# A change to a kernel

A Trainium2 kernel in raw Bass. Each change is traced through the code before it is run; then its result is given, and at the end why.

## The inputs

From the reference program:

~~~python
kernel_name = 'mk_xattn_seq_d2_seqx_r2_f949a3'
~~~

The reference program's inputs, by name, type and shape:

~~~text
x: float32 [8, 100, 640]
ctx_2048: float32 [8, 722, 1024]
fside_S_0: float32 [100]
L0_xattn_Wq: float32 [640, 640]
L0_xattn_Wk: float32 [640, 1024]
L0_xattn_Wv: float32 [640, 1024]
L0_xattn_Wk_ip: float32 [640, 1024]
L0_xattn_Wv_ip: float32 [640, 1024]
L0_xattn_Wo: float32 [640, 640]
L0_xattn_bo: float32 [640]
L1_xattn_Wq: float32 [640, 640]
L1_xattn_Wk: float32 [1024, 640]
L1_xattn_Wv: float32 [1024, 640]
L1_xattn_Wk_ip: float32 [1024, 640]
L1_xattn_Wv_ip: float32 [1024, 640]
L1_xattn_Wout: float32 [640, 640]
L1_xattn_bout: float32 [640]
~~~

## The kernel

This version passes the check below. Parts that the changes do not touch are left out, as marked.

~~~python
from contextlib import ExitStack
import concourse.bass as bass
import numpy as np
from concourse import mybir
ALU = mybir.AluOpType
ACT = mybir.ActivationFunctionType
AX = mybir.AxisListType
F32 = mybir.dt.float32
F32R = mybir.dt.float32r
F16 = mybir.dt.float16
BF16 = mybir.dt.bfloat16
I32 = mybir.dt.int32
P = 128
B, S, C, CC = 8, 100, 640, 1024
TOK = 722
# ... lines 16 to 20 left out
G = H // HG
KT = CC // P
CT = C // P
# ... lines 24 to 40 left out
STEPS = B * G
QK = KT // 4
QW = QK * C
CH = KT * IP // 2
CB = 10400
ORDER = (0, 2, 1, 3)
# ... lines 47 to 58 left out
def xattn_pair_kernel(nc, ctx_d, text_d, x_d, w_d, wq_d, wo_d, bias_d, mask_d, const_d, sel_d, kd, qd, vd, cd, out_d):
    with ExitStack() as stack:
# ... lines 61 to 64 left out
        def sem(name):
            return stack.enter_context(nc.semaphore(name))
        w_hl = sb("w_hl", [P, 2, 2, KT, C], F16)
        cbuf = sb("cbuf", [P, 2, CB], F16)
        raw = sb("raw", [P, KT * TW], F32)
        t_hl = sb("t_hl", [P, 2, KT, TW], F16)
        qo = sb("qo", [P, CT, B * S], F32)
        extra = sb("extra", [P, CT * MT], F32)
        def c_part(b, m):
            return cbuf[:, b, m * KT * IP:(m + 1) * KT * IP].rearrange("p (k t) -> p k t", k=KT)
# ... lines 75 to 80 stand in the diff
        wo = (raw[:, 0:CT * C].rearrange("p (k n) -> p k n", k=CT), wq)
        x_raw = raw[:, CT * C:CT * (C + MT)].rearrange("p (c t) -> p c t", c=CT)
        xq = ((x_first, x_late), (x_first, x_raw))
# ... lines 84 to 114 left out
        bias = sb("bias", [P, LAYERS, CT], F32)
# ... lines 116 to 124 left out
        wparts = sb("wparts", [P, 2, 4], F32)
# ... lines 126 to 132 left out
        qs = sb("qs", [P, 6], F32)
        qparts = sb("qparts", [P, 2 * CT], F32)
# ... lines 135 to 146 left out
        pv = psum("pv", [P, 2, 512])
        const_in, ready, sel_in = sem("const_in"), sem("ready"), sem("sel_in")
        x_in, wq_in, wo_in = (sem("x_in0"), sem("x_in1")), sem("wq_in"), sem("wo_in")
# ... lines 150 to 156 stand in the diff
        ctx_low = (sem("ctx_low_even"), sem("ctx_low_odd"))
        c_out, c_load = (sem("c_out0"), sem("c_out1")), (sem("c_load0"), sem("c_load1"))
        bank_full, bank_free = (sem("bank_full0"), sem("bank_full1")), (sem("bank_free0"), sem("bank_free1"))
        kt_high, kt_low, kt_out = sem("kt_high"), sem("kt_low"), (sem("kt_out0"), sem("kt_out1"))
        vt_high, vt_low, vt_out = sem("vt_high"), sem("vt_low"), (sem("vt_out0"), sem("vt_out1"))
        tile_pads, odd_unit_ok, odd_at, odd_scaled, odd_placed = (sem("tile_pads"), sem("odd_unit_ok"), sem("odd_at"),
                                                                  sem("odd_scaled"), sem("odd_placed"))
        q_parts, q_chain, q_hi_ok, q_lo_ok, qw_out = (sem("q_parts"), sem("q_chain"), sem("q_hi_ok"), sem("q_lo_ok"),
                                                      sem("qw_out"))
        qp_in, kp_in, vt_in = ((sem(f"{n}0"), sem(f"{n}1")) for n in ("qp_in", "kp_in", "vt_in"))
        kthl_in = sem("kthl_in")
        row_full, row_free = sem("row_full"), sem("row_free")
        k_full, k_high, k_low, kw_out = sem("k_full"), sem("k_high"), sem("k_low"), sem("kw_out")
        v_full, v_high, v_low = sem("v_full"), sem("v_high"), sem("v_low")
        units_ok, scale_steps, row_scale, back_ok, zeroed, pads = (sem("units_ok"), sem("scale_steps"), sem("row_scale"),
                                                                   sem("back_ok"), sem("zeroed"), sem("pads"))
        probs, semq_ok, sem_ok, mxh_ok = sem("probs"), sem("semq_ok"), sem("sem_ok"), sem("mxh_ok")
        s_full, p_high, p_low = sem("s_full"), sem("p_high"), (sem("p_low_dve"), sem("p_low_pool"))
        pv_tile, pv_read, norm, o_sum = sem("pv_tile"), sem("pv_read"), sem("norm"), sem("o_sum")
        y_out = sem("y_out")
# ... lines 177 to 182 stand in the diff
        def on_pool(j):
            return j in POOL_LOW
# ... lines 185 to 190 left out
        first_use = []
        for l in range(LAYERS):
            first_use += [("out", l - 1, 0, c) for c in range(CT)] if l else []
# ... lines 194 to 201 stand in the diff
        def bank_ready(eng, *name):
            n = USE[name]
# ... lines 204 to 211 left out
            eng.wait_ge(bank_free[n % 2], n // 2 + 1)
        row_names = []
# ... lines 214 to 220 stand in the diff
                for g in range(G):
                    u = l * STEPS + i * G + g
                    ahead = l and i < B - 1
                    row_names += [("ctx", i + 1)] if l == 0 and g == 1 and i < B - 1 else []
                    row_names += [(("logit", "pT", "semq")[g - 2], i + 1)] if ahead and g >= 2 else []
                    row_names += [("oT", u - 1)] if u % STEPS else []
                    row_names += [("ti", i + 1)] if ahead and g == 3 else []
                    if u + 1 < (l + 1) * STEPS:
                        row_names += [("max", u + 1, h) for h in range(HG)] + [("shift", u + 1)]
        row_names.append(("oT", LAYERS * STEPS - 1))
        ROW = {name: n for n, name in enumerate(row_names)}
# ... lines 232 to 247 left out
        def _(sp):
# ... lines 249 to 258 left out
            def place_k(n):
                b, g = n // G % B, n % G
                sp.wait_ge(k_low, 2 * n + 2)
                sp.dma_start(kd[b, g, :, :, IPO:KW], khl).then_inc(kw_out, 16)
                sp.wait_ge(kw_out, 16 * (n + 1))
                need(sp, s_full, NT * (n - 1))
                for m, part in enumerate((0, 0, 1)):
                    sp.dma_start(kp[m * D:(m + 1) * D, n % 2],
                                 kd[b, g, :, part].rearrange("(h d) t -> d h t", h=HG)).then_inc(kp_in[n % 2], 16)
# ... lines 268 to 285 left out
            def store_half(r, m):
                split_done(sp, r)
                a, b = 2 * m * CH, 2 * (m + 1) * CH
                sp.dma_start(cd[r][:, a:b], cbuf[:, r % 2, a:b]).then_inc(c_out[r % 2], 16)
            def fetch_half(i, m):
                a, b = 2 * m * CH, 2 * (m + 1) * CH
                sp.wait_ge(c_out[i % 2], placed(i, 32))
                sp.wait_ge(v_full, 2 * (LAYERS - 1) * STEPS + 2 * G * (i - 1))
                sp.dma_start(cbuf[:, i % 2, a:b], cd[i][:, a:b]).then_inc(c_load[i % 2], 16)
            def bulk(l, i, g):
                if l == 0:
# ... lines 297 to 307 left out
                    if g == 2 and i == B - 1:
                        sp.wait_ge(c_out[0], 32 * B // 2)
                        sp.dma_start(wq, wq_d[1]).then_inc(wq_in, 16)
                else:
# ... lines 312 to 315 left out
                    if g == 4 and i == B - 2:
                        sp.wait_ge(v_full, 2 * (LAYERS * STEPS - G))
# ... lines 318 to 329 left out
            for l in range(LAYERS):
# ... lines 331 to 342 left out
                sp.wait_ge(vt_out[1], 16 * 2 * (l + 1))
                sp.dma_start(kp[IPO:P].rearrange("p b h t -> p (b h t)"), sel_d).then_inc(sel_in, 16)
# ... lines 345 to 357 stand in the diff
                        u = l * STEPS + i * G + g
                        if exists(u + 1, l):
# ... lines 360 to 367 left out
                        if exists(u + 2, l):
                            place_k(u + 2)
                        bulk(l, i, g)
            for half in range(2):
                for c in range(CT):
                    bank_done(sp, "out", 1, half, c)
                    sp.dma_start(out_d[half][:, c], xq[1][half][:, c, :]).then_inc(y_out, 16)
            sp.wait_ge(y_out, 16 * 2 * CT)
        @block.tensor
        def _(pe):
            def linear(weight, src, *name):
                _, _, half, c = name
                bank, full = bank_ready(pe, *name)
                for k in range(CT):
                    mm = nc.tensor.matmul(bank[:, 0:MT], weight[:, k, c * P:(c + 1) * P], src[:, k],
                                          start=(k == 0), stop=(k == CT - 1))
                mm.then_inc(full, 1)
            def q_tile(l, half, c):
                if c == 0:
                    pe.wait_ge(wq_in, 16 * (l + 1))
                    if l:
                        for t in range(CT):
                            bank_done(pe, "out", 0, half, t)
                    else:
                        pe.wait_ge(x_in[half], 16)
                linear(wq, xq[l][half], "q", l, half, c)
            def out_tile(l, half, c):
                if c == 0:
                    row_done(pe, "oT", (l + 1) * STEPS - 1 - (0 if half else STEPS // 2))
                    if half == 0:
                        pe.wait_ge(wo_in, 16 * (l + 1))
                        pe.wait_ge(v_low, 2 * (l + 1) * STEPS)
                linear(wo[l], qo[:, :, half * MT:(half + 1) * MT], "out", l, half, c)
# ... lines 401 to 410 left out
            def ip_weights(v, a, b):
                return [lambda k, m=m: w_hl[:, m, v, k, a:b] for m in range(2)]
# ... lines 413 to 420 left out
            def weight_turn(l, m):
                turn(ws, w_chain, 5 * (4 * l + m) + 1, "w", l, m)
            def kt_unit(l, g):
                if g == 0:
                    pe.wait_ge(w_low, 16 * l + 4)
                    if l == 0:
                        for s in t_low:
                            pe.wait_ge(s, KT // 2)
                for c in range(2):
                    bank, full = bank_ready(pe, "kt", l, g, c)
                    a = ODDS + c * 4 * TEXT
                    pairs(bank[:, 0:4 * TEXT], text_weights(0, g * P, (g + 1) * P), texts(a, a + 4 * TEXT)
                          ).then_inc(full, 1)
            def vt_unit(l, t):
                if t == 0:
                    pe.wait_ge(w_low, 16 * l + 8)
                for c in range(2):
                    bank, full = bank_ready(pe, "vt", l, t, c)
                    a = ODDS + t * P
                    b = min(a + P, TW)
                    pairs(bank[0:b - a, 0:C // 2], texts(a, b), text_weights(1, c * C // 2, (c + 1) * C // 2)
# ... lines 442 to 448 stand in the diff
                          ).then_inc(full, 1)
            def context_ready(r, k):
                if r < B:
                    pe.wait_ge(ctx_low[k % 2], r * (KT // 2) + k // 2 + 1)
                elif k == 0:
# ... lines 454 to 460 stand in the diff
                each = (lambda k: context_ready(r, k)) if g == 0 and c == 0 else None
                mm = pairs(banks[c][:, 0:w], ip_weights(0, g * P, (g + 1) * P), ips(r, a, a + w), ks, each)
                if half:
                    mm.then_inc(k_full, 1)
            def v_tile(n, t):
# ... lines 466 to 471 stand in the diff
                if t >= 4:
                    mm.then_inc(v_full, 1)
# ... lines 474 to 510 left out
            def weigh(u, j):
                low_done(pe, u, j)
                if j == 0:
                    pe.wait_ge(v_low, 2 * u + 2)
# ... lines 515 to 559 left out
            def window(l, i, g):
# ... lines 561 to 571 left out
                if l == 0 and g == 1 and i < B - 1:
                    turn(cs, ctx_chain, 5 * (i + 1) + 1, "ctx", i + 1)
# ... lines 574 to 605 left out
                if more2:
                    k_part(k, 0, 0)
# ... lines 608 to 611 left out
                if more2:
                    k_part(k, 0, 1)
                weigh(u, 4)
                max_scores(n, 2)
                if more2:
                    k_part(k, 1, 0)
# ... lines 618 to 621 left out
                if more2:
                    k_part(k, 1, 1)
# ... lines 624 to 631 left out
            for c in range(4):
                q_tile(0, 0, c)
# ... lines 634 to 664 stand in the diff
                    window(0, i, g)
            q_tile(1, 0, 0)
            o_turn(STEPS - 1)
            q_tile(1, 0, 1)
            weight_turn(1, 0)
            for c in range(2, CT):
                q_tile(1, 0, c)
            for c in range(CT):
                out_tile(0, 1, c)
            weight_turn(1, 1)
            for c in range(CT):
                q_tile(1, 1, c)
            weight_turn(1, 2)
            kt_unit(1, 0), kt_unit(1, 1), kt_unit(1, 2)
            weight_turn(1, 3)
            kt_unit(1, 3), kt_unit(1, 4)
            turn(qs, q_chain, 6, "q", 1)
            for t in range(TT):
                vt_unit(1, t)
            for c in range(2):
                bank_done(pe, "vt", 1, TT - 1, c)
            pe.wait_ge(w_low, 28)
            for c in range(2):
# ... lines 688 to 693 stand in the diff
            turn_probs(0)
            text_ip(0)
# ... lines 696 to 703 stand in the diff
                    window(1, i, g)
            o_turn(2 * STEPS - 1)
            for c in range(CT):
# ... lines 707 to 732 stand in the diff
                nc.scalar.activation(t_hl[:, 0, k, :], text_raw[:, k, :], ACT.Copy,
                                     scale=1.0 if k % 2 else ts[:, 4:5]).then_inc(t_high, 1)
            def split_context(r, k):
                if k % 2:
                    act.wait_ge(ctx_scaled, r * (KT // 2) + (k // 2 + 1))
                nc.scalar.activation(c_part(r % 2, 0)[:, k, :], ctx_raw[:, k, :], ACT.Copy,
                                     scale=1.0 if k % 2 else csb[:, r, 0:1]).then_inc(ctx_high, 1)
            def fetch_context(i):
                act.wait_ge(c_out[i % 2], placed(i, 32))
                act.dma_start(cbuf[:, i % 2, 0:2 * KT * IP], cd[i]).then_inc(c_load[i % 2], 32)
            def q_tile(l, half, c):
                bank, free = bank_filled(act, "q", l, half, c)
                nc.scalar.activation(qo[:, c, half * MT:(half + 1) * MT], bank[:, 0:MT], ACT.Copy).then_inc(free, 1)
            def q_split(r):
                act.wait_ge(q_chain, 5 * (r // B) + 5)
                need(act, qw_out, 16 * r)
                if r > B:
                    row_done(act, "logit", r - B - 1)
                nc.scalar.activation(qhl[:, 0, 0:G * S].rearrange("p (g q) -> p g q", g=G), q_rows(r),
                                     ACT.Copy, scale=qs[:, 4:5]).then_inc(q_hi_ok, 1)
            def kt_unit(l, g):
                n = G * l + g
                if g < 2:
                    act.wait_ge(tile_pads, l + 1)
                for c in range(2):
                    bank, _ = bank_filled(act, "kt", l, g, c)
                    if c == 0 and g >= 2:
                        act.wait_ge(kt_out[g % 2], 32 * (3 if g % 2 == 0 else 2) * l + 32 * (g // 2))
                    nc.scalar.activation(kt[g % 2][:, 0, 4 * c:4 * c + 4, 0:TEXT],
                                         bank[:, 0:4 * TEXT].rearrange("p (b t) -> p b t", b=4), ACT.Copy,
                                         scale=VSC).then_inc(kt_high, 1)
            def vt_unit(l, t):
                n = min(P, B * TEXT - t * P)
                for c in range(2):
                    bank, _ = bank_filled(act, "vt", l, t, c)
                    if c == 0 and t >= 2:
                        act.wait_ge(vt_out[t % 2], 16 * (3 if t % 2 == 0 else 2) * l + 16 * (t // 2))
                    nc.scalar.activation(vt[t % 2][0:n, c * H // 2:(c + 1) * H // 2, 0:D],
                                         bank[0:n, 0:C // 2].rearrange("p (h d) -> p h d", d=D), ACT.Copy,
                                         scale=VSC).then_inc(vt_high, 1)
            def odd_unit(l):
                act.wait_ge(odd_unit_ok, l + 1)
                need(act, odd_at, 16 * l * B)
                for c in range(2):
                    bank, free = bank_filled(act, "odd", l, 0, c)
                    nc.scalar.activation(odd_v[:, c * C // 2:(c + 1) * C // 2], bank[0:ODDS, 0:C // 2], ACT.Copy,
                                         scale=oinv[0:ODDS, :]).then_inc(free, 1)
            def k_unit(n, c):
                act.wait_ge(k_full, 2 * n + (c + 1))
                if c == 0:
                    need(act, kw_out, 16 * n)
                a, w = (0, N0) if c == 0 else (N0, N1)
                nc.scalar.activation(khl[:, 0, a:a + w], banks[c][:, 0:w], ACT.Copy, scale=VSC).then_inc(k_high, 1)
            def v_unit(n, c):
                act.wait_ge(v_full, 2 * n + (c + 1))
                if c == 0:
                    need(act, pv_tile, NT * (n - 1))
                    nc.scalar.activation(vst[:, n % 2, 2:6, :, 0:D].rearrange("p t h d -> p (t h) d"),
                                         bankA.rearrange("p (n d) -> p n d", d=D), ACT.Copy,
                                         scale=VSC).then_inc(v_high, 1)
                else:
                    nc.scalar.activation(vst[:, n % 2, 6, :, 0:D], bankB[:, 0:P].rearrange("p (n d) -> p n d", d=D),
                                         ACT.Copy, scale=VSC).then_inc(v_high, 1)
# ... lines 796 to 805 left out
            def o_turn(u):
                row_filled(act, "oT", u)
                i, g = u // G % B, u % G
                nc.scalar.activation(qo[:, g, i * S:(i + 1) * S], rows[:, 0, 0:S], ACT.Copy).then_inc(row_free, 1)
# ... lines 810 to 815 left out
            def semantic(i):
# ... lines 817 to 819 left out
                nc.scalar.activation(sem_hi[:, i % 2, IPO:KW], semq[i % 2], ACT.Copy).then_inc(sem_ok, 1)
            def window(l, i, g):
# ... lines 822 to 825 left out
                def split():
                    for k in splits:
                        split_context(r + 1, k)
                        break
                if u % STEPS and more:
                    k_unit(n, 1)
                exps(u, 0)
                if l == 0 and i < B - 1 and g == 1:
                    act.wait_ge(ctx_chain, 5 * (r + 1) + 5)
                    if r >= 1:
                        act.wait_ge(c_out[(r + 1) % 2], placed(r - 1, 32))
                    else:
                        act.wait_ge(w_low, 16)
# ... lines 839 to 856 left out
                split()
                if g == 1 and i < B - 1:
# ... lines 859 to 910 stand in the diff
            for c in range(CT):
# ... lines 912 to 917 stand in the diff
            fetch_context(1)
            kt_unit(1, 3), kt_unit(1, 4)
            for t in range(TT):
                vt_unit(1, t)
            for c in range(2):
                bank_done(act, "vt", 1, TT - 1, c)
            q_split(B)
            act.wait_ge(kt_out[0], 192)
# ... lines 926 to 936 stand in the diff
            o_turn(2 * STEPS - 1)
        @block.gpsimd
        def _(pool):
# ... lines 940 to 963 left out
            def split_text(k):
                pool.wait_ge(t_high, k + 1)
                nc.gpsimd.tensor_tensor(t_hl[:, 1, k, :], text_raw[:, k, :], t_hl[:, 0, k, :],
                                        ALU.subtract).then_inc(t_low[1], 1)
# ... lines 968 to 972 left out
            def split_context(r, k):
                pool.wait_ge(ctx_high, r * KT + (k + 1))
                nc.gpsimd.tensor_tensor(c_part(r % 2, 1)[:, k, :], ctx_raw[:, k, :], c_part(r % 2, 0)[:, k, :],
                                        ALU.subtract).then_inc(ctx_low[1], 1)
# ... lines 977 to 994 left out
            def window(l, i, g):
# ... lines 996 to 1001 left out
                if l == 0 and i < B - 1 and g in (1, 2):
                    a = 4 * (g - 1)
                    chores = iter((lambda: split_context(r + 1, a + 1), lambda: split_context(r + 1, a + 3)))
# ... lines 1005 to 1027 left out
            for k in range(1, KT, 2):
                split_text(k)
            for k in range(1, KT, 2):
                scale_context(0, k)
            for k in range(1, KT, 2):
                split_context(0, k)
            for l in range(LAYERS):
                if l:
                    row_filled(pool, "oT", STEPS - 1)
                    clear_tiles(l)
                    for c in range(CT):
# ... lines 1039 to 1050 left out
        def _(dve):
            def turned_max(ap, *name):
                row_filled(dve, *name)
                nc.vector.tensor_reduce(ap[:, 1:2], rows[:, 0, 0:P], AX.X, ALU.max).then_inc(row_free, 1)
                row_done(dve, *name)
            def scale_chain(ap, chain, base, s_out, inv_out, top=TOP):
# ... lines 1057 to 1059 left out
                                        ALU.bitwise_and).then_inc(chain, 1)
                dve.wait_ge(chain, base + 3)
                nc.vector.tensor_scalar(inv_out, ap[:, 3:4], 1.0 / top, None, ALU.mult).then_inc(chain, 1)
# ... lines 1063 to 1070 stand in the diff
                if l or m:
                    dve.wait_ge(w_chain, 5 * (4 * l + m))
                nc.vector.tensor_reduce(ws[:, 0:1], wparts[:, m % 2], AX.X, ALU.max).then_inc(w_chain, 1)
            def weight_scale(l, m):
                w = ORDER[m]
                turned_max(ws, "w", l, m)
                scale_chain(ws, w_chain, 5 * (4 * l + m), wscale[:, w:w + 1], winv[:, w:w + 1])
            def weight_low(l, n):
                m, a = n // 4, n % 4 * QK
# ... lines 1080 to 1086 stand in the diff
                for q in qs:
                    weight_part(l, 4 * m + q)
            def weight_lows(l, m, qs):
                for q in qs:
                    weight_low(l, 4 * m + q)
            def text_part(k):
                dve.wait_ge(text_in, 16)
                nc.vector.tensor_reduce(cparts[:, k:k + 1], text_raw[:, k, :], AX.X, ALU.max,
# ... lines 1095 to 1099 left out
            def context_part(r, k):
                dve.wait_ge(ctx_in[k // 4], r * 16 + 16)
                nc.vector.tensor_reduce(cparts[:, k:k + 1], ctx_raw[:, k, :], AX.X, ALU.max,
                                        apply_absolute_value=True).then_inc(ctx_parts, 1)
            def context_max(r):
                dve.wait_ge(ctx_parts, r * KT + KT)
                nc.vector.tensor_reduce(cs[:, 0:1], cparts[:], AX.X, ALU.max).then_inc(ctx_chain, 1)
            def context_scale(r):
                turned_max(cs, "ctx", r)
                scale_chain(cs, ctx_chain, 5 * r, csb[:, r, 0:1], csb[:, r, 1:2])
            def context_low(r, k):
                dve.wait_ge(ctx_high, r * KT + (k + 1))
                nc.vector.scalar_tensor_tensor(c_part(r % 2, 1)[:, k, :], ctx_raw[:, k, :], csb[:, r, 0:1],
                                               c_part(r % 2, 0)[:, k, :], ALU.mult, ALU.subtract).then_inc(ctx_low[0], 1)
            def kt_unit(l, g):
                for c in range(2):
                    n = 2 * (G * l + g) + c
                    dve.wait_ge(kt_high, n + 1)
                    bank, free = bank_filled(dve, "kt", l, g, c)
                    nc.vector.scalar_tensor_tensor(kt[g % 2][:, 1, 4 * c:4 * c + 4, 0:TEXT],
                                                   bank[:, 0:4 * TEXT].rearrange("p (b t) -> p b t", b=4), VSC,
                                                   kt[g % 2][:, 0, 4 * c:4 * c + 4, 0:TEXT], ALU.mult,
                                                   ALU.subtract).then_inc(free, 1)
                    bank_done(dve, "kt", l, g, c)
                    nc.vector.memset(sm[:, 3:4], 0.0).then_inc(kt_low, 1)
            def vt_unit(l, t):
                n = min(P, B * TEXT - t * P)
                for c in range(2):
                    dve.wait_ge(vt_high, 2 * (TT * l + t) + c + 1)
                    bank, free = bank_filled(dve, "vt", l, t, c)
                    hi, lo = (vt[t % 2][0:n, c * H // 2:(c + 1) * H // 2, m * D:(m + 1) * D] for m in range(2))
                    nc.vector.scalar_tensor_tensor(lo, bank[0:n, 0:C // 2].rearrange("p (h d) -> p h d", d=D), VSC, hi,
                                                   ALU.mult, ALU.subtract).then_inc(free, 1)
                    bank_done(dve, "vt", l, t, c)
                    nc.vector.memset(sm[:, 3:4], 0.0).then_inc(vt_low, 1)
            def out_tile(l, half, c):
                bank, free = bank_filled(dve, "out", l, half, c)
                x = xq[1][half]
                if l == 0:
                    dve.wait_ge(x_in[half], 32)
                nc.vector.scalar_tensor_tensor(x[:, c, :], bank[:, 0:MT], bias[:, l, c:c + 1], x[:, c, :],
                                               ALU.add, ALU.add).then_inc(free, 1)
            def q_part(l, half, c):
                bank_done(dve, "q", l, half, c)
                n = CT * half + c
                nc.vector.tensor_reduce(qparts[:, n:n + 1], qo[:, c, half * MT:(half + 1) * MT], AX.X, ALU.max,
                                        apply_absolute_value=True).then_inc(q_parts, 1)
            def q_max(l):
                dve.wait_ge(q_parts, 2 * CT * (l + 1))
                nc.vector.tensor_reduce(qs[:, 0:1], qparts[:], AX.X, ALU.max).then_inc(q_chain, 1)
            def q_scale(l):
                turned_max(qs, "q", l)
                scale_chain(qs, q_chain, 5 * l, qs[:, 4:5], qs[:, 5:6], TOPQ)
            def q_split(r):
                dve.wait_ge(q_hi_ok, r + 1)
                nc.vector.scalar_tensor_tensor(qhl[:, 1, 0:G * S].rearrange("p (g q) -> p g q", g=G), q_rows(r),
                                               qs[:, 4:5], qhl[:, 0, 0:G * S].rearrange("p (g q) -> p g q", g=G),
                                               ALU.mult, ALU.subtract).then_inc(q_lo_ok, 1)
# ... lines 1158 to 1186 left out
            def k_unit(n, c):
                dve.wait_ge(k_high, 2 * n + (c + 1))
                a, w = (0, N0) if c == 0 else (N0, N1)
                nc.vector.scalar_tensor_tensor(khl[:, 1, a:a + w], banks[c][:, 0:w], VSC, khl[:, 0, a:a + w],
                                               ALU.mult, ALU.subtract).then_inc(k_low, 1)
            def v_unit(n, c):
# ... lines 1193 to 1200 left out
                nc.vector.scalar_tensor_tensor(low, src.rearrange("p (n d) -> p n d", d=D), VSC, high,
                                               ALU.mult, ALU.subtract).then_inc(v_low, 1)
# ... lines 1203 to 1229 left out
            def normalise(u):
# ... lines 1231 to 1236 left out
                for b in range(2):
                    nc.vector.tensor_reduce(acc[:, b], out[:, b, :, 0:2 * D].rearrange("s h (m d) -> s h d m", m=2),
                                            AX.X, ALU.add).then_inc(pv_read if b else norm, 1)
# ... lines 1240 to 1249 left out
            def logits(i):
# ... lines 1251 to 1253 left out
                nc.vector.tensor_reduce(sm[:, 0:1], rows[0:S, 0, 0:TEXT], AX.X, ALU.max).then_inc(probs, 1)
# ... lines 1255 to 1257 left out
            def text_probs(i):
                base = 5 * i
                row_done(dve, "logit", i)
                nc.vector.tensor_reduce(sm[:, 2:3], pr[:, 0:TEXT], AX.X, ALU.add).then_inc(probs, 1)
# ... lines 1262 to 1283 left out
            def window(l, i, g):
# ... lines 1285 to 1340 left out
                if more:
# ... lines 1342 to 1344 left out
                    if more2:
                        k_unit(k, 0)
# ... lines 1347 to 1355 left out
                if l == 0 and i < B - 1 and g == 0:
                    context_max(i + 1)
                if g == 1 and i < B - 1:
                    q_split(r + 1)
# ... lines 1360 to 1369 left out
            weight_parts(0, 0, range(4))
            weight_max(0, 0)
            for k in range(KT):
                text_part(k)
            weight_scale(0, 0)
            dve.wait_ge(t_parts, KT)
            nc.vector.tensor_reduce(ts[:, 0:1], cparts[:], AX.X, ALU.max).then_inc(t_chain, 1)
            weight_lows(0, 0, range(4))
            turned_max(ts, "text")
# ... lines 1379 to 1425 stand in the diff
                    window(0, i, g)
            normalise(STEPS - 1)
            weight_parts(1, 0, range(4))
            weight_max(1, 0)
            weight_scale(1, 0)
            weight_lows(1, 0, range(4))
            weight_parts(1, 1, range(4))
            weight_max(1, 1)
            for c in range(CT):
                q_part(1, 0, c)
            for c in range(CT):
                out_tile(0, 1, c)
            weight_scale(1, 1)
            weight_lows(1, 1, range(4))
            weight_parts(1, 2, range(4))
            weight_max(1, 2)
            for c in range(CT):
                q_part(1, 1, c)
            q_max(1)
            weight_scale(1, 2)
            weight_lows(1, 2, range(4))
            kt_unit(1, 0)
            weight_parts(1, 3, range(4))
            weight_max(1, 3)
            kt_unit(1, 1), kt_unit(1, 2)
            weight_scale(1, 3)
            weight_lows(1, 3, range(4))
            kt_unit(1, 3), kt_unit(1, 4)
            q_scale(1)
            layer_scale(1)
            for t in range(TT):
                vt_unit(1, t)
            q_split(B)
# ... lines 1459 to 1471 stand in the diff
                    window(1, i, g)
            normalise(2 * STEPS - 1)
            for c in range(CT):
                out_tile(1, 1, c)
def kernel(x, ctx_2048, fside_S_0, L0_xattn_Wq, L0_xattn_Wk, L0_xattn_Wv, L0_xattn_Wk_ip, L0_xattn_Wv_ip,
# ... lines 1477 to 1483 left out
    ctx = np.asarray(ctx_2048).transpose(0, 2, 1).reshape(B, KT, P, TOK).transpose(0, 2, 1, 3)
    ip = ctx[:, :, :, TEXT:]
    odd = ip[:, :, :, 0:ODD].transpose(1, 2, 0, 3).reshape(P, KT, ODDS)
    text = ctx[:, :, :, 0:TEXT].transpose(1, 2, 0, 3).reshape(P, KT, B * TEXT)
    xs = np.asarray(x).reshape(2, MT, CT, P).transpose(0, 3, 2, 1)
# ... lines 1489 to 1493 left out
    arrays = {
        "ctx": ip.reshape(B, P, KT * IP),
# ... lines 1496 to 1498 left out
        "wq": np.stack([rows_first(np.asarray(L0_xattn_Wq).T), rows_first(L1_xattn_Wq)]).reshape(LAYERS, P, CT, C),
        "wo": np.stack([rows_first(np.asarray(L0_xattn_Wo).T), rows_first(L1_xattn_Wout)]).reshape(LAYERS, P, CT, C),
        "bias": np.stack([np.asarray(b).reshape(CT, P).T for b in (L0_xattn_bo, L1_xattn_bout)], axis=1),
# ... lines 1502 to 1512 left out
    out = nc.dram_tensor("out_dram", (2, P, CT, MT), F32, kind="ExternalOutput").ap()
# ... lines 1514 to 1516 left out
~~~

## The check

Each version is built for the chip and then run in the instruction-level simulator with its race detector on. The run must end, and the outputs must be finite and agree with the reference within bounds. A version can fail by a data race, a semaphore race, a deadlock, NaN or inf, wrong values, a read of memory that it has not written, or a refusal by the build. The simulator fills memory that was never written with NaN and refuses most reads of bytes that still belong to an earlier tile.

## Change 1, to the kernel above

~~~diff
--- before.py
+++ after.py
@@ -75,6 +75,8 @@
         ctx_raw = raw[:, 0:KT * IP].rearrange("p (k t) -> p k t", k=KT)
         text_raw = raw[:, :].rearrange("p (k t) -> p k t", k=KT)
         slots = [cbuf[:, 1, 2 * n * QW:2 * (n + 1) * QW].bitcast(F32) for n in range(4)]
+        halves = [w_hl[:, m, 1].rearrange("p k c -> p (k c)").bitcast(F32) for m in range(2)]
+        slots += [halves[n // 2][:, n % 2 * QW:(n % 2 + 1) * QW] for n in range(4)]
         wq = cbuf[:, 0, 0:2 * CT * C].bitcast(F32).rearrange("p (k n) -> p k n", k=CT)
         x_late = cbuf[:, 0, 2 * CT * C:2 * CT * (C + MT)].bitcast(F32).rearrange("p (c t) -> p c t", c=CT)
         x_first = extra[:, :].rearrange("p (c t) -> p c t", c=CT)
@@ -150,7 +152,7 @@
         text_in, t_parts, t_chain, t_high, t_scaled = (sem("text_in"), sem("t_parts"), sem("t_chain"), sem("t_high"),
                                                        sem("t_scaled"))
         t_low = (sem("t_low_even"), sem("t_low_odd"))
-        w_in = [sem(f"w_in{n}") for n in range(4)]
+        w_in = [sem(f"w_in{n}") for n in range(8)]
         w_parts, w_chain, w_high, w_low = sem("w_parts"), sem("w_chain"), sem("w_high"), sem("w_low")
         ctx_in, ctx_parts, ctx_chain, ctx_high, ctx_scaled = ((sem("ctx_in0"), sem("ctx_in1")), sem("ctx_parts"), sem("ctx_chain"),
                                                               sem("ctx_high"), sem("ctx_scaled"))
@@ -177,6 +179,10 @@
         def need(eng, s, n):
             if n > 0:
                 eng.wait_ge(s, n)
+        def slot(m, q):
+            return 4 * (m == 1) + q
+        def landed(l, m):
+            return 16 * (l + 1 if m == 1 else 3 * l + (1, 0, 2, 3)[m])
         def split_done(eng, r):
             for s in ctx_low:
                 eng.wait_ge(s, (r + 1) * KT // 2)
@@ -194,8 +200,8 @@
             first_use += [("q", l, 0, c) for c in range(CT)]
             if l:
                 first_use += [("out", l - 1, 1, c) for c in range(CT)] + [("q", l, 1, c) for c in range(CT)]
+            first_use += [] if l else [("q", l, 1, c) for c in range(CT)]
             first_use += [("kt", l, g, c) for g in range(G) for c in range(2)]
-            first_use += [] if l else [("q", l, 1, c) for c in range(CT)]
             first_use += [("vt", l, t, c) for t in range(TT) for c in range(2)] + [("odd", l, 0, c) for c in range(2)]
         first_use += [("out", LAYERS - 1, half, c) for half in range(2) for c in range(CT)]
         USE = {name: n for n, name in enumerate(first_use)}
@@ -214,7 +220,7 @@
         for l in range(LAYERS):
             row_names += [("oT", STEPS - 1)] if l else []
             row_names += [("w", l, 0)] + ([] if l else [("text",)]) + [("w", l, 1), ("w", l, 2)]
-            row_names += [("w", l, 3), ("q", l)] if l else [("ctx", 0), ("w", l, 3), ("q", l)]
+            row_names += [("w", l, 3), ("q", l)] if l else [("ctx", 0), ("q", l), ("w", l, 3)]
             row_names += [(n, 0) for n in ("logit", "pT", "ti", "semq")] if l else []
             row_names += [("max", l * STEPS, h) for h in range(HG)] + [("shift", l * STEPS)]
             for i in range(B):
@@ -345,13 +351,12 @@
                 if l:
                     place_kt(0)
                 place_q(l * B)
-                place_k(l * STEPS)
+                place_k(l * STEPS), place_k(l * STEPS + 1)
                 sp.wait_ge(pads, l + 1)
                 place_vt(l * STEPS)
                 for c in range(2):
                     bank_done(sp, "odd", l, 0, c)
                 place_odd(l * B)
-                place_k(l * STEPS + 1)
                 for i in range(B):
                     r = l * B + i
                     for g in range(G):
@@ -442,7 +447,7 @@
                           ).then_inc(full, 1)
             def odd_unit(l):
                 pe.wait_ge(w_low, 16 * (l + 1))
-                pe.wait_ge(k_low, 2 * l * STEPS + 2)
+                pe.wait_ge(k_low, 2 * l * STEPS + 4)
                 for c in range(2):
                     bank, full = bank_ready(pe, "odd", l, 0, c)
                     pairs(bank[:, 0:C // 2], texts(0, P), ip_weights(1, c * C // 2, (c + 1) * C // 2)
@@ -454,7 +459,9 @@
                     pe.wait_ge(c_load[r % 2], placed(r % B, 32))
             def k_part(n, c, half):
                 r, g = n // G, n % G
-                if half == 0:
+                if half == 0 and n % STEPS == 1:
+                    pe.wait_ge(k_low, 2 * (n - 1) + c + 1)
+                elif half == 0:
                     need(pe, v_low, 2 * (n - 1) + c + 1 if n % STEPS else 0)
                 a, w = (0, N0) if c == 0 else (N0, N1)
                 ks = range(half * KT // 2, (half + 1) * KT // 2)
@@ -466,6 +473,8 @@
                 r, g, c = n // G, n % G, int(t == 5)
                 if t in (1, 5):
                     pe.wait_ge(k_low, 2 * n + c + 1)
+                    if n % STEPS == 1:
+                        pe.wait_ge(v_low, 2 * (n - 1) + c + 1)
                 at = (t - 1) % 4 * P
                 a = ODD + (t - 1) * P
                 mm = pairs(banks[c][:, at:at + P], ips(r, a, a + P), ip_weights(1, g * P, (g + 1) * P))
@@ -634,31 +643,31 @@
             weight_turn(0, 0)
             q_tile(0, 0, 4)
             turn(ts, t_chain, 1, "text")
-            kt_unit(0, 0), kt_unit(0, 1)
+            for c in range(CT):
+                q_tile(0, 1, c)
+            kt_unit(0, 0)
             weight_turn(0, 1)
-            kt_unit(0, 2), kt_unit(0, 3), kt_unit(0, 4)
-            q_tile(0, 1, 0), q_tile(0, 1, 1)
+            for g in range(1, G):
+                kt_unit(0, g)
             weight_turn(0, 2)
-            q_tile(0, 1, 2), q_tile(0, 1, 3), q_tile(0, 1, 4)
-            vt_unit(0, 0)
+            vt_unit(0, 0), vt_unit(0, 1)
             turn(cs, ctx_chain, 1, "ctx", 0)
-            vt_unit(0, 1), vt_unit(0, 2)
-            weight_turn(0, 3)
-            vt_unit(0, 3)
+            vt_unit(0, 2)
             turn(qs, q_chain, 1, "q", 0)
-            vt_unit(0, 4)
+            vt_unit(0, 3), vt_unit(0, 4)
             for c in range(2):
                 bank_done(pe, "vt", 0, TT - 1, c)
             pe.wait_ge(w_low, 12)
             for c in range(2):
                 k_part(0, c, 0), k_part(0, c, 1)
+            weight_turn(0, 3)
+            for c in range(2):
+                k_part(1, c, 0), k_part(1, c, 1)
             odd_unit(0)
             for c in range(2):
                 bank_done(pe, "odd", 0, 0, c)
             for t in range(1, NT):
                 v_tile(0, t)
-            for c in range(2):
-                k_part(1, c, 0), k_part(1, c, 1)
             first_step(0)
             for i in range(B):
                 for g in range(G):
@@ -688,6 +697,8 @@
                 k_part(STEPS, c, 0), k_part(STEPS, c, 1)
             pe.wait_ge(pads, 2)
             logits(0)
+            for c in range(2):
+                k_part(STEPS + 1, c, 0), k_part(STEPS + 1, c, 1)
             odd_unit(1)
             for c in range(2):
                 bank_done(pe, "odd", 1, 0, c)
@@ -696,8 +707,6 @@
             for t in range(1, NT):
                 v_tile(STEPS, t)
             semantic(0)
-            for c in range(2):
-                k_part(STEPS + 1, c, 0), k_part(STEPS + 1, c, 1)
             first_step(1)
             for i in range(B):
                 for g in range(G):
@@ -707,26 +716,26 @@
                 out_tile(1, 1, c)
         @block.scalar
         def _(act):
-            def load_quarter(l, n):
-                if l or n >= 4:
-                    if n >= 4:
-                        act.wait_ge(w_low, 16 * l + n - 3)
-                    else:
-                        act.wait_ge(v_full, 2 * STEPS)
-                        act.wait_ge(c_out[1], 32 * B // 2)
-                w, q = ORDER[n // 4], n % 4
-                act.dma_start(slots[n % 4], w_d[l * 4 + w][:, q * QW:(q + 1) * QW]).then_inc(w_in[n % 4], 16)
-            def split_weight(l, m):
+            def load_quarter(l, m, q):
+                if m >= 2:
+                    act.wait_ge(w_low, 16 * l + (0, 0, 0, 8)[m] + q + 1)
+                elif l:
+                    act.wait_ge(v_full, 2 * STEPS)
+                    act.wait_ge(c_out[1], 32 * B // 2)
+                act.dma_start(slots[slot(m, q)], w_d[l * 4 + ORDER[m]][:, q * QW:(q + 1) * QW]
+                              ).then_inc(w_in[slot(m, q)], 16)
+            def split_weight(l, m, qs=range(4)):
                 act.wait_ge(w_chain, 5 * (4 * l + m) + 5)
-                for q in range(4):
+                if m == 3:
+                    act.wait_ge(w_low, 16 * l + 8)
+                for q in qs:
                     a = q * QK
                     out = tw[:, 0, m] if m < 2 else w_hl[:, 0, m - 2]
-                    nc.scalar.activation(out[:, a:a + QK, :].rearrange("p k c -> p (k c)"), slots[q], ACT.Copy,
+                    nc.scalar.activation(out[:, a:a + QK, :].rearrange("p k c -> p (k c)"), slots[slot(m, q)], ACT.Copy,
                                          scale=wscale[:, ORDER[m]:ORDER[m] + 1]).then_inc(w_high, 1)
-                    if q and m < 3:
-                        load_quarter(l, 4 * m + 3 + q)
-                if m < 3:
-                    load_quarter(l, 4 * m + 7)
+            def load_weight(l, m):
+                for q in range(4):
+                    load_quarter(l, m, q)
             def split_text(k):
                 if k % 2:
                     act.wait_ge(t_scaled, k // 2 + 1)
@@ -859,52 +868,63 @@
                     q_split(r + 1)
                 if more2:
                     k_unit(k, 0)
-            for q in range(4):
-                load_quarter(0, q)
+            load_weight(0, 0), load_weight(0, 1)
             for c in range(4):
                 q_tile(0, 0, c)
             split_weight(0, 0)
             q_tile(0, 0, 4)
             act.wait_ge(t_chain, 5)
-            for k in range(KT):
+            for k in range(0, KT, 2):
                 split_text(k)
-            kt_unit(0, 0), kt_unit(0, 1), kt_unit(0, 2)
-            split_weight(0, 1)
+            q_tile(0, 1, 0)
+            load_weight(0, 2)
+            for k in range(1, KT, 2):
+                split_text(k)
+            for c in range(1, CT):
+                q_tile(0, 1, c)
+            kt_unit(0, 0), kt_unit(0, 1)
+            split_weight(0, 1, (0, 1))
+            kt_unit(0, 2)
+            split_weight(0, 1, (2, 3))
             kt_unit(0, 3), kt_unit(0, 4)
-            q_tile(0, 1, 0), q_tile(0, 1, 1)
-            q_tile(0, 1, 2), q_tile(0, 1, 3), q_tile(0, 1, 4)
-            split_weight(0, 2)
             vt_unit(0, 0)
+            split_weight(0, 2, (0, 1))
+            vt_unit(0, 1)
+            split_weight(0, 2, (2, 3))
+            load_weight(0, 3)
             act.wait_ge(ctx_chain, 5)
-            for k in range(KT):
+            vt_unit(0, 2)
+            for k in range(4):
                 split_context(0, k)
-            vt_unit(0, 1), vt_unit(0, 2), vt_unit(0, 3)
-            split_weight(0, 3)
+            vt_unit(0, 3)
+            for k in range(4, KT):
+                split_context(0, k)
+            vt_unit(0, 4)
             for h in range(2):
                 split_done(act, 0)
                 act.dma_start(raw[:, h * CH:(h + 1) * CH], ctx_d[1][:, h * CH:(h + 1) * CH]).then_inc(ctx_in[h], 16)
-            vt_unit(0, 4)
             for c in range(2):
                 bank_done(act, "vt", 0, TT - 1, c)
             q_split(0)
             act.wait_ge(kt_out[0], 96)
             act.wait_ge(vt_out[0], 48)
             k_unit(0, 0), k_unit(0, 1)
+            split_weight(0, 3)
+            k_unit(1, 0), k_unit(1, 1)
             odd_unit(0)
             act.wait_ge(pads, 1)
             v_unit(0, 0), v_unit(0, 1)
-            k_unit(1, 0), k_unit(1, 1)
             for i in range(B):
                 for g in range(G):
                     if i == B - 1 and g == G - 1:
-                        for q in range(4):
-                            load_quarter(1, q)
+                        load_weight(1, 0), load_weight(1, 1)
                     window(0, i, g)
             q_tile(1, 0, 0)
             o_turn(STEPS - 1)
             q_tile(1, 0, 1)
             row_filled(act, "oT", STEPS - 1)
             split_weight(1, 0)
+            load_weight(1, 2)
             for c in range(2, CT):
                 q_tile(1, 0, c)
             split_weight(1, 1)
@@ -912,6 +932,7 @@
                 q_tile(1, 1, c)
             fetch_context(0)
             split_weight(1, 2)
+            load_weight(1, 3)
             kt_unit(1, 0), kt_unit(1, 1), kt_unit(1, 2)
             split_weight(1, 3)
             act.wait_ge(w_low, 32)
@@ -926,11 +947,11 @@
             act.wait_ge(vt_out[0], 96)
             k_unit(STEPS, 0), k_unit(STEPS, 1)
             logits(0)
+            k_unit(STEPS + 1, 0), k_unit(STEPS + 1, 1)
             odd_unit(1)
             act.wait_ge(pads, 2)
             v_unit(STEPS, 0), v_unit(STEPS, 1)
             semantic(0)
-            k_unit(STEPS + 1, 0), k_unit(STEPS + 1, 1)
             for i in range(B):
                 for g in range(G):
                     window(1, i, g)
@@ -1063,8 +1084,9 @@
                 dve.wait_ge(chain, base + 4)
                 nc.vector.reciprocal(s_out, inv_out).then_inc(chain, 1)
             def weight_part(l, n):
-                dve.wait_ge(w_in[n % 4], 16 * (4 * l + n // 4 + 1))
-                nc.vector.tensor_reduce(wparts[:, n // 4 % 2, n % 4:n % 4 + 1], slots[n % 4], AX.X, ALU.max,
+                m, q = n // 4, n % 4
+                dve.wait_ge(w_in[slot(m, q)], landed(l, m))
+                nc.vector.tensor_reduce(wparts[:, m % 2, q:q + 1], slots[slot(m, q)], AX.X, ALU.max,
                                         apply_absolute_value=True).then_inc(w_parts, 1)
             def weight_max(l, m):
                 dve.wait_ge(w_parts, 16 * l + 4 * m + 4)
@@ -1080,7 +1102,7 @@
                 w = ORDER[m]
                 dve.wait_ge(w_high, 16 * l + n + 1)
                 dst = [tw[:, p, m] if m < 2 else w_hl[:, p, m - 2] for p in range(2)]
-                nc.vector.scalar_tensor_tensor(dst[1][:, a:a + QK, :].rearrange("p k c -> p (k c)"), slots[n % 4],
+                nc.vector.scalar_tensor_tensor(dst[1][:, a:a + QK, :].rearrange("p k c -> p (k c)"), slots[slot(m, n % 4)],
                                                wscale[:, w:w + 1], dst[0][:, a:a + QK, :].rearrange("p k c -> p (k c)"),
                                                ALU.mult, ALU.subtract).then_inc(w_low, 1)
             def weight_parts(l, m, qs):
@@ -1379,47 +1401,52 @@
             scale_chain(ts, t_chain, 0, ts[:, 4:5], ts[:, 5:6])
             for k in range(0, KT, 2):
                 text_low(k)
-            weight_parts(0, 1, range(2))
-            kt_unit(0, 0)
-            weight_parts(0, 1, range(2, 4))
+            weight_parts(0, 1, range(4))
             weight_max(0, 1)
-            kt_unit(0, 1)
-            weight_scale(0, 1)
-            kt_unit(0, 2)
-            weight_lows(0, 1, range(4))
-            kt_unit(0, 3)
             for c in range(CT):
                 q_part(0, 0, c)
-            kt_unit(0, 4)
-            weight_parts(0, 2, range(4))
+            kt_unit(0, 0)
+            weight_scale(0, 1)
+            kt_unit(0, 1)
+            weight_lows(0, 1, (0, 1))
+            weight_parts(0, 2, (0, 1))
+            kt_unit(0, 2)
+            weight_lows(0, 1, (2, 3))
+            weight_parts(0, 2, (2, 3))
+            kt_unit(0, 3)
             weight_max(0, 2)
-            weight_scale(0, 2)
-            for k in range(KT):
-                context_part(0, k)
-            context_max(0)
-            weight_lows(0, 2, range(4))
-            vt_unit(0, 0)
-            context_scale(0)
-            weight_parts(0, 3, range(4))
-            weight_max(0, 3)
-            for k in range(0, KT, 2):
-                context_low(0, k)
-            vt_unit(0, 1)
             for c in range(CT):
                 q_part(0, 1, c)
             q_max(0)
+            kt_unit(0, 4)
+            weight_scale(0, 2)
+            for k in range(4):
+                context_part(0, k)
+            vt_unit(0, 0)
+            weight_lows(0, 2, (0, 1))
+            for k in range(4, KT):
+                context_part(0, k)
+            context_max(0)
+            vt_unit(0, 1)
+            context_scale(0)
+            weight_lows(0, 2, (2, 3))
             vt_unit(0, 2)
+            q_scale(0)
+            context_low(0, 0), context_low(0, 2)
+            vt_unit(0, 3)
+            context_low(0, 4), context_low(0, 6)
+            weight_parts(0, 3, (0, 1))
+            vt_unit(0, 4)
+            weight_parts(0, 3, (2, 3))
+            weight_max(0, 3)
+            q_split(0)
+            k_unit(0, 0), k_unit(0, 1)
             weight_scale(0, 3)
-            vt_unit(0, 3)
-            q_scale(0)
             weight_lows(0, 3, range(4))
-            vt_unit(0, 4)
+            k_unit(1, 0), k_unit(1, 1)
             layer_scale(0)
-            q_split(0)
             new_scale(0)
-            k_unit(0, 0), k_unit(0, 1)
             v_unit(0, 0), v_unit(0, 1)
-            k_unit(1, 0), k_unit(1, 1)
             first_step(0)
             for i in range(B):
                 for g in range(G):
@@ -1459,13 +1486,13 @@
             new_scale(B)
             k_unit(STEPS, 0), k_unit(STEPS, 1)
             logits(0)
+            k_unit(STEPS + 1, 0), k_unit(STEPS + 1, 1)
             text_probs(0)
             probs_put(0)
             text_ip(0)
             v_unit(STEPS, 0), v_unit(STEPS, 1)
             semantic(0)
             semantic_low(0)
-            k_unit(STEPS + 1, 0), k_unit(STEPS + 1, 1)
             first_step(1)
             for i in range(B):
                 for g in range(G):
~~~

### Trace

1. The diff in order.
- `halves` makes four extra F32 slots inside `w_hl[:, m, 1]`; `slots` grows from 4 to 8.
- `w_in` grows to 8 semaphores.
- `slot` and `landed` are new index helpers.
- `first_use` moves the layer-0 `("q",0,1,c)` uses ahead of `kt`.
- `row_names` puts `("q",0)` before `("w",0,3)`.
- SP issues `place_k(l*STEPS+1)` before `place_vt` and `place_odd`.
- `odd_unit` waits `k_low` at +4; `k_part` and `v_tile` get a case for `n % STEPS == 1`.
- PE prologues are reordered in both layers.
- ACT gets new `load_quarter`, `split_weight` and `load_weight`. Its prologue is reordered, with `split_text` run over even k first and odd k later.
- DVE `weight_part` and `weight_low` use `slot`, and both prologues are reordered.
- No Pool line changes.

2. Slot shapes. `w_hl` is `[P, 2, 2, KT, C]` in F16, with KT=8 and C=640. `w_hl[:, m, 1]` holds 5120 F16, which is 2560 F32. QW = 2*640 = 1280, so each half holds two quarters: slots 4,5 in half 0 and slots 6,7 in half 1. The growth in bytes is zero. The DMA target is SBUF and the scale source is F32, as for the old slots. This is legal.

3. Is a slot in `w_hl[:, :, 1]` overwritten while weight m=1 is still being read? Only m=3 writes that area: `out = ... w_hl[:, 0, m - 2]` on ACT, and `dst[1]` on DVE. ACT first runs `act.wait_ge(w_low, 16 * l + 8)`, which covers the eight lows of m=0 and m=1. The DVE writes follow `w_high` of m=3. In layer 1, `load_weight(1, 1)` follows `act.wait_ge(v_full, 2 * STEPS)`, after the last layer-0 v tile has read the old contents. Closed.

4. `w_in` counts. Slots 0 to 3 receive m=0, 2, 3: values 16, 32, 48 in layer 0 and 64, 80, 96 in layer 1. `landed` gives 3*l + 1, 2, 3 times 16, the same numbers. Slots 4 to 7 receive m=1 once a layer: 16, then 32. Reload of m=2 quarter q waits `w_low >= 16l+q+1`, the low of m=0 quarter q. Reload of m=3 waits `16l+8+q+1`, the low of m=2 quarter q. No two DMAs are in flight on one semaphore, because the DVE low that gates a reload already followed the full earlier count.

5. Bank uses in layer 0: q half 0 has n=0..4, q half 1 has 5..9, kt 10..19, vt 20..29, odd 30,31. PE runs q(0,1) before `kt_unit(0, 0)`, and ACT runs its q tiles before its kt units. DVE runs kt then vt. The orders agree.

6. Rows: PE turns w0, text, w1, w2, ctx, q, w3. DVE takes `weight_scale(0,0)`, text, w1, w2, `context_scale(0)`, `q_scale(0)`, `weight_scale(0,3)`. This agrees with `row_names`.

7. k banks. `k_part(1,c,0)` waits `k_low >= c+1`, so the scores of k unit 0 are evacuated from `banks[c]`. `odd_unit(0)` waits `k_low >= 4`, so both k units are out before odd uses them. `v_tile(0,...)` follows odd's `bank_done`. `v_tile(1,1)` and `v_tile(1,5)` wait `v_low >= 1` and `>= 2`. In layer 1, n=41 waits `v_low >= 81` and `82`. Closed by these waits.

8. Can SP deadlock with the earlier `place_k(1)`? It waits `k_low >= 4`. ACT `k_unit(1,0)` waits `kw_out >= 16`, given by `place_k(0)`, which SP issues first. DVE reaches `k_unit(1,·)` after `weight_scale(0,3)`, whose row PE turns after `k_part(0)`. None of these printed steps waits on `place_vt` or `place_odd`. For n=41, `need(sp, s_full, NT*40)` asks only for layer-0 scores. No cycle is seen.

9. Text split. ACT now runs `for k in range(0, KT, 2): split_text(k)`, then `q_tile(0, 1, 0)`, `load_weight(0, 2)`, then `for k in range(1, KT, 2): split_text(k)`. Each `activation` writes `t_hl[:, 0, k, :]` and adds 1 to `t_high`. The increments therefore stand for k = 0, 2, 4, 6, 1, 3, 5, 7 at counts 1 to 8. Do the consumers still count that way?

10. Pool's consumer is printed and unchanged: `pool.wait_ge(t_high, k + 1)`, then a `tensor_tensor` that reads `t_hl[:, 0, k, :]`, run for k = 1, 3, 5, 7.
- k=1: waits 2, met when ACT has done k=0 and k=2. The data is written at count 5.
- k=3: waits 4, met after k=6. The data comes at count 6.
- k=5: waits 6, met after k=3. The data comes at count 7.
- k=7: waits 8, correct.
Before the change the counts matched k+1 exactly. Three of four reads are now unordered with their writes.

11. Does another wait rescue k=1? `t_scaled` runs from the scaling of odd k to ACT, so it orders the raw data before ACT's write, not ACT's write before Pool's read. The printed Pool loop has only the `t_high` wait. The code before that loop is left out, but it was written for in-order counts, and the printed lines give it no later `t_high` condition. The Trainium skill's overview says engines are independent and that unsynchronised access to the same memory is a real hazard. ACT additionally passes `q_tile(0,1,0)` and the `w_low` waits of `load_weight(0,2)` between count 4 and count 5, which widens the gap.

12. DVE `text_low(k)` for even k has its wait left out. If it counts k+1, then k=0, 2, 4, 6 wait 1, 3, 5, 7, which is late but safe: even k=6 is at count 4. No deadlock follows, since ACT's odd splits need only `t_scaled`, q(0,1,0) and `w_low >= 4`, which DVE produced before `turned_max(ts, "text")`.

13. Context split keeps the order k = 0..7 on ACT, in 0..3 and 4..7, so Pool's `r * KT + (k + 1)` still matches. It overwrites `wq` and `x_late` in `cbuf[:, 0]`, but ACT's q tiles of half 1 have passed `bank_filled`, so those matmuls are done. Closed.

14. Weighing. The slots, banks, rows and semaphore totals hold. The one fault is the `t_high` count against the even-first order: Pool may read `t_hl[:, 0, 1, :]` while ACT has not written it, with nothing to order the two. If timing is kind the values can be right, but the pair is unordered on every schedule, and the race detector is on. The same fault could show as a read of unwritten bytes if Pool arrives early. A data race on `t_hl` in the layer-0 prologue is the expected first failure.

Verdict before the run: it fails with a data race (chance of passing: 5 in 100).

### Result

The version failed with a data race.

~~~text
RaceCondition: Single-core race (core 0)
READ(raw) without proper synchronization with prior op WRITE(raw) which is Pool instruction #14, but this READ is only synchronized with Pool instructions through #8.
Prior Instruction I-31013 :  PL TensorTensor wait:S[t_chain]>=5 out=[dt.float32@raw_set+656:[[5248, 128], [1, 656]]] in=[dt.float32@raw_set+656:[[5248, 128], [1, 656]], dt.float32@ts_set+4:[[6, 128], [0, 656]]] op=AluOpType.mult  update:S[t_scaled]++1
Current Instruction I-31018 :  PL TensorTensor wait:S[t_high]>=2 out=[dt.float16@t_hl_set+5904:[[10496, 128], [1, 656]]] in=[dt.float32@raw_set+656:[[5248, 128], [1, 656]], dt.float16@t_hl_set+656:[[10496, 128], [1, 656]]] op=AluOpType.subtract  update:S[t_low_odd]++1
~~~

## Trying a fix

Step 10 found this fault. The current Pool TensorTensor, `wait:S[t_high]>=2`, is `split_text(1)` at offset 656. The named pair is its `raw` read after Pool instruction #14's scaling write; its proof through `t_scaled` and ACT arrives only at count 5. Pool's threshold must become 5 to 8.

~~~diff
--- before.py
+++ after.py
@@ -984,5 +984,5 @@
                                         ALU.mult).then_inc(t_scaled, 1)
             def split_text(k):
-                pool.wait_ge(t_high, k + 1)
+                pool.wait_ge(t_high, KT // 2 + k // 2 + 1)
                 nc.gpsimd.tensor_tensor(t_hl[:, 1, k, :], text_raw[:, k, :], t_hl[:, 0, k, :],
                                         ALU.subtract).then_inc(t_low[1], 1)
~~~

For k = 1, 3, 5, 7 the wait becomes 5, 6, 7, 8, exactly ACT's odd increments, each after its `t_scaled` wait. That orders both the `raw` and the `t_hl` reads. ACT needs no `t_low` for those splits, so no cycle appears. The left-out wait of `text_low` is likely k + 1, late but safe. The remaining risk is a second fault in the reordered prologues that this early race hid. Chance of passing: 86 in 100.

The patched version passed the check.

The run confirms that waits of 5 to 8 close the reported pair and that the check finds no second fault behind it; the patched version was not run on a chip. The patch cures the fault, adds no order beyond the matching split, and gives up neither the even-first order nor any other part of the change. ACT's two split loops, put back in ascending order, are another place to mend, but that would give up the even-first order. The forecast's remark on `text_low` was a guess at a left-out line.

## Why change 1 failed

A count names a chunk only through the order in which the producer increments, and a wait passes on the waits that the producer made before that increment. The rule rests on the printed lines and the message. Before the change ACT split k in ascending order, so Pool's `k + 1` named ACT's split of the same k, and for odd k that split had waited `t_scaled`. One wait thus covered both ACT's write of `t_hl` and Pool's own scaling of `raw`.

On a chip the named pair covers the same partitions on each core, and the GPSIMD page warns only about partitions a different core wrote. The unordered ACT-to-Pool read of `t_hl` is a real cross-engine hazard, so a chip would be harmed (not run).

The trace in hindsight. Steps 9 and 10 decided it, and both hold when recounted.

Step 14 is false in "A data race on `t_hl` in the layer-0 prologue is the expected first failure": the reported pair is Pool's write and read of `raw`. Step 11 asked only whether `t_scaled` orders ACT's write for Pool. It missed that the old count also returned Pool's own scaling to Pool.

Two slips do not touch the verdict. Step 7 says "scores" for what `k_part` leaves in `banks[c]`: these are the k products that `k_unit` splits. Step 4 gives the DVE low as the gate of a reload, but the first layer-1 loads, of m=0 and m=1, are gated by `v_full` and `c_out[1]` instead.

Step 12 rested on the left-out wait of `text_low`, and step 11 partly on the left-out Pool lines. The failing run settles that no hidden wait ordered the k=1 scaling before that read. The `t_hl` pair is not named by the message. The passing run, with only Pool's threshold changed, bears out that the slots, banks, rows and remaining waits needed no mending for the check.

To carry over. When a producer loop that bumps one counting semaphore is reordered, recompute which chunk each consumer's count stands for. Check also which earlier waits the producer passed on through that count, including those covering the consumer's own earlier writes.
